# A change to a kernel

A Trainium2 kernel in Tile for eight cores. Each change is traced through the code before it is run; then its result is given, and at the end why.

## The inputs

From the reference program:

~~~python
kernel_name = 'mk_adaln_d1_jaxref_r8_d61b3a'
_drawn_inputs = setup_float32
def setup_float32(seed: int=0):
    np.random.seed(seed)
    _w = jnp.asarray
    def _L0_attn_setup():
        import jax, jax.numpy as jnp
        import numpy as np
        INFTY_APPROX = 1e+30
        ROTARY_BASE = 10000.0
        ATTN_SCALE = 1.0 / 128.0
        def rope(x):
            T, D = (x.shape[-2], x.shape[-1])
            half = D // 2
            pos = jnp.arange(T, dtype=jnp.float32)[:, None]
            freqs = jnp.power(ROTARY_BASE, -jnp.arange(half, dtype=jnp.float32) / half)[None, :]
            rad = pos * freqs
            cos = jnp.cos(rad).astype(x.dtype)
            sin = jnp.sin(rad).astype(x.dtype)
            even, odd = jnp.split(x, 2, axis=-1)
            r_even = even * cos - odd * sin
            r_odd = even * sin + odd * cos
            return jnp.concatenate([r_even, r_odd], axis=-1)
        key = jax.random.key(0)
        ks = jax.random.split(key, 5)
        B, T, M, H, D = (2, 256, 256, 16, 128)
        stddev = M ** (-0.5)
        return {'x': jax.random.normal(ks[0], (B, T, M), dtype=jnp.float32), 'wq': stddev * jax.random.normal(ks[1], (M, H, D), dtype=jnp.float32), 'wk': stddev * jax.random.normal(ks[2], (M, H, D), dtype=jnp.float32), 'wv': stddev * jax.random.normal(ks[3], (M, H, D), dtype=jnp.float32), 'wo': stddev * jax.random.normal(ks[4], (H, D, M), dtype=jnp.float32)}
    _L0_attn_in = _L0_attn_setup()
    def _L0_ffn_setup():
        import jax, jax.numpy as jnp
        import numpy as np
        B, S, H, E, K, I = (2, 128, 256, 32, 8, 96)
        key = jax.random.key(0)
        ks = jax.random.split(key, 5)
        scaled = lambda k, shp, fan: jax.random.normal(k, shp, jnp.float32) * fan ** (-0.5)
        return {'hidden_states': jax.random.normal(ks[0], (B, S, H), jnp.float32), 'router_w': scaled(ks[1], (E, H), H), 'w_gate': scaled(ks[2], (E, H, I), H), 'w_up': scaled(ks[3], (E, H, I), H), 'w_down': scaled(ks[4], (E, I, H), I)}
    _L0_ffn_in = _L0_ffn_setup()
    _L0_c = _w((lambda *s: np.random.randn(*s).astype(np.float32) * 0.05)(4, 256))
    _L0_wmod = _w((lambda *s: np.random.randn(*s).astype(np.float32) * 0.05)(256, 6 * 256) * 256 ** (-0.5))
    _d = {'L0_attn_x': _L0_attn_in['x'], 'L0_attn_wq': _L0_attn_in['wq'], 'L0_attn_wk': _L0_attn_in['wk'], 'L0_attn_wv': _L0_attn_in['wv'], 'L0_attn_wo': _L0_attn_in['wo'], 'L0_ffn_router_w': _L0_ffn_in['router_w'], 'L0_ffn_w_gate': _L0_ffn_in['w_gate'], 'L0_ffn_w_up': _L0_ffn_in['w_up'], 'L0_ffn_w_down': _L0_ffn_in['w_down'], 'L0_c': _L0_c, 'L0_wmod': _L0_wmod}
    _x0 = _d['L0_attn_x']
    _d['L0_attn_x'] = jax.random.normal(jax.random.fold_in(jax.random.key(0), 1), (4, 512, 256), dtype=_x0.dtype)
    del _x0
    return _d
def setup_float32(seed=0):
    import zlib
    import numpy as np
    out = dict(_drawn_inputs(seed))
    spreads = {}
    factors = {'L0_attn_wq': 7.871, 'L0_attn_wk': 7.798}
    for name, (base, spread) in spreads.items():
        noise = np.random.default_rng([zlib.crc32(name.encode()), seed]).standard_normal(out[name].shape)
        drawn = base * np.exp(spread * noise) if base else spread * noise
        out[name] = jnp.asarray(drawn.astype(out[name].dtype))
    for name, factor in factors.items():
        out[name] = (out[name] * factor).astype(out[name].dtype)
    return out
def setup_inputs():
    return {k: jnp.asarray(v).astype(jnp.bfloat16) for k, v in setup_float32(0).items()}
~~~

## The kernel

This version passes the check below.

~~~python
import numpy as np
import ml_dtypes
import concourse.bass as bass
import concourse.tile as tile
from concourse import mybir
from concourse.libnrt import (
    PhysicalAddress,
    get_dma_mask_from_physical,
    logical_to_physical_core_id,
)
BF = mybir.dt.bfloat16
F32 = mybir.dt.float32
AF = mybir.ActivationFunctionType
OP = mybir.AluOpType
ENG = mybir.EngineType
T, M, D, HL = 512, 256, 128, 8
E, I = 32, 96
NT = E * I // 128
def input_shard_spec():
    ab = ("core_a", "core_b")
    return {
        "L0_attn_x": (ab, None, None),
        "L0_attn_wq": (None, "hbm", None),
        "L0_attn_wk": (None, "hbm", None),
        "L0_attn_wv": (None, "hbm", None),
        "L0_attn_wo": ("hbm", None, None),
        "L0_c": (ab, None),
    }
def rope_tables():
    half = D // 2
    pos = np.arange(T, dtype=np.float32)[None, :]
    fr = np.power(np.float32(10000.0), -np.arange(half, dtype=np.float32) / half)[:, None]
    rad = pos * fr
    c, s = np.cos(rad), np.sin(rad)
    return np.concatenate([c, c], 0), np.concatenate([-s, s], 0)
def peer(arm, rank):
    lg = arm.logical - arm.logical % 8 + rank
    ph = logical_to_physical_core_id(lg, arm.node_id_4, trn_type="TRN2")
    return ph, PhysicalAddress.from_phys(ph)
def pick(mask, taken, n):
    free = mask & ~taken
    bits = [e for e in range(16) if free >> e & 1][:n]
    assert len(bits) == n, (hex(mask), hex(taken))
    return sum(1 << e for e in bits)
def kernel(tc, ins, outs):
    nc = tc.nc
    out = outs[0]
    x, wq, wk, wv = (ins["L0_attn_" + k] for k in ("x", "wq", "wk", "wv"))
    wo = ins["L0_attn_wo"]
    c, wmod, rw = ins["L0_c"], ins["L0_wmod"], ins["L0_ffn_router_w"]
    wg, wu, wd = (ins["L0_ffn_w_" + k] for k in ("gate", "up", "down"))
    cos_np, sin_np = rope_tables()
    cs_dram = nc.inline_tensor(np.stack([cos_np, sin_np], 1).astype(ml_dtypes.bfloat16), "rope_cs")
    id_dram = nc.inline_tensor(np.eye(128).astype(ml_dtypes.bfloat16), "ident_bf")
    wdr_t = nc.dram_tensor("w_bounce", [E, 256], BF)
    with (
        tc.sbuf_pool(name="const", bufs=1) as cp,
        tc.sbuf_pool(name="work", bufs=2) as wp,
        tc.sbuf_pool(name="deep", bufs=4) as dp,
        tc.psum_pool(name="ps", bufs=1) as pp,
    ):
        def bank(name, dtype=F32):
            n = 2 if name in ("a", "s") else 1
            return pp.tile([128, 512 if dtype == F32 else 1024], dtype, name=name, bufs=n)
        x_sb = cp.tile([128, 4, M], BF, name="x_sb")
        c_sb = cp.tile([128, 2], BF, name="c_sb")
        wm_sb = cp.tile([128, 2, 6 * M], BF, name="wm_sb")
        ident = cp.tile([128, 128], BF, name="ident")
        wqk_sb = cp.tile([128, 2, 2, HL * D], BF, name="wqk_sb")
        wv_sb = cp.tile([128, 2, HL * D], BF, name="wv_sb")
        cs_sb = cp.tile([128, 2, T], BF, name="cs_sb")
        wo_sb = cp.tile([128, HL, M], BF, name="wo_sb")
        xo_sb = cp.tile([128, 2, M], BF, name="xo_sb")
        rw_sb = cp.tile([32, M], BF, name="rw_sb")
        wg_sb = cp.tile([128, 2, E * I], BF, name="wg_sb")
        wu_sb = cp.tile([128, 2, E * I], BF, name="wu_sb")
        wd_sb = cp.tile([128, NT, M], BF, name="wd_sb")
        xr = x[0, :, :].rearrange("(t p) m -> p t m", p=128)
        wmr = wmod[:, :].rearrange("(k p) n -> p k n", p=128)
        wqr = [w[:, :, :].rearrange("(k p) h d -> p k (h d)", p=128) for w in (wq, wk)]
        wvr = wv[:, :, :].rearrange("(k p) h d -> p k (h d)", p=128)
        wdr = wd[:, :, :].rearrange("e i m -> (e i) m").rearrange("(t p) m -> p t m", p=128)
        def load_wqk(h0, h1):
            for i in range(2):
                nc.sync.dma_start(wqk_sb[:, i, :, h0 * D:h1 * D], wqr[i][:, :, h0 * D:h1 * D])
        def load_expert_in(g, w, w_sb):
            for k in range(2):
                nc.sync.dma_start(
                    w_sb[:, k, :].rearrange("p (e i) -> p e i", e=E)[:, g * 8:(g + 1) * 8, :],
                    w[g * 8:(g + 1) * 8, k * 128:(k + 1) * 128, :].rearrange("e p i -> p e i"),
                )
        def late_loads(h):
            if h == 0:
                nc.sync.dma_start(wv_sb[:, :, 512:], wvr[:, :, 512:])
                load_wqk(2, 4)
            elif h == 1:
                nc.sync.dma_start(wm_sb[:, :, 512:], wmr[:, :, 512:])
                load_wqk(4, 8)
            elif h == 2:
                nc.sync.dma_start(wo_sb[:], wo[:, :, :].rearrange("h d m -> d h m"))
                hbm = nc.sync.partition_id() % 2
                nc.sync.dma_start(
                    xo_sb[:], x[0, bass.ds(hbm * 256, 256), :].rearrange("(t p) m -> p t m", p=128))
                nc.sync.dma_start(rw_sb[:], rw[:, :])
            elif h < 7:
                load_expert_in(h - 3, wg, wg_sb)
                load_expert_in(h - 3, wu, wu_sb)
            else:
                for g in range(2):
                    nc.sync.dma_start(wd_sb[:, g * 12:(g + 1) * 12, :], wdr[:, g * 12:(g + 1) * 12, :])
        with tc.manual_schedule(engines={ENG.PE, ENG.Activation, ENG.DVE, ENG.Pool, ENG.SP}):
            nc.sync.dma_start(x_sb[:, 0:2, :], xr[:, 0:2, :])
            nc.scalar.dma_start(c_sb[:], c[0, :].rearrange("(k p) -> p k", p=128))
            nc.sync.dma_start(x_sb[:, 2:4, :], xr[:, 2:4, :])
            nc.scalar.dma_start(wm_sb[:, :, 0:512], wmr[:, :, 0:512])
            nc.sync.dma_start(ident[:], id_dram[:, :])
            load_wqk(0, 2)
            nc.sync.dma_start(cs_sb[:], cs_dram[:, :, :])
            nc.sync.dma_start(wv_sb[:, :, 0:512], wvr[:, :, 0:512])
            nc.scalar.preload_act_table_set("natural_log_exp_and_others")
            ones = cp.tile([128, 512], BF, name="ones")
            zeros = cp.tile([128, 128], BF, name="zeros")
            eps = cp.tile([128, 1], F32, name="eps")
            v_sb = cp.tile([128, 4, HL, 132], BF, name="v_sb")
            nc.vector.memset(zeros[:], 0.0)
            nc.vector.memset(ones[:], 1.0)
            nc.vector.memset(eps[:], 1e-5)
            og = cp.tile([128, 2, M], BF, name="og")
            gout = cp.tile([128, 2, 8, M], BF, name="gout")
            nc.gpsimd.memset(v_sb[:, :, :, 128:129], 1.0)
            nc.gpsimd.memset(gout[:], 0.0)
            with tc.collective(replica_groups=[list(range(8))], shared_outs=[og[:], gout[:]], sems=3) as cc:
                wacc = [bank("w0"), bank("w1")]
                def clear_wacc(stop):
                    for w in wacc:
                        nc.tensor.matmul(w[:], zeros[:], ones[:], start=True, stop=stop)
                for i in range(7):
                    clear_wacc(i < 6)
                def norm_scale(mv, rs):
                    nc.scalar.activation(rs, mv, AF.Ln, bias=eps[:])
                    nc.scalar.activation(rs, rs, AF.Exp, scale=-0.5)
                sc = cp.tile([128, 2], BF, name="sc")
                sc_bc = cp.tile([128, 2, 128], BF, name="sc_bc")
                ce = cp.tile([128, 2], F32, name="ce")
                st1 = cp.tile([128, 4, 6], F32, name="st1")
                mv1 = cp.tile([128, 4, 2], F32, name="mv1")
                rs1 = cp.tile([128, 4], F32, name="rs1")
                xn = cp.tile([128, 4, M], BF, name="xn")
                modT = cp.tile([128, 8], F32, name="modT")
                hT = cp.tile([128, 2, T], BF, name="hT")
                nc.scalar.activation(ce[:], c_sb[:], AF.Exp, scale=-1.0)
                for t in range(2):
                    nc.vector.bn_stats(st1[:, t, :], x_sb[:, t, :])
                for t in range(2):
                    nc.vector.bn_aggr(mv1[:, t, :], st1[:, t, :])
                norm_scale(mv1[:, 0:2, 1], rs1[:, 0:2])
                nc.vector.tensor_scalar_add(ce[:], ce[:], 1.0)
                nc.vector.reciprocal(ce[:], ce[:])
                nc.vector.tensor_mul(sc[:], c_sb[:], ce[:])
                for t in range(2, 4):
                    nc.vector.bn_stats(st1[:, t, :], x_sb[:, t, :])
                for t in range(2, 4):
                    nc.vector.bn_aggr(mv1[:, t, :], st1[:, t, :])
                norm_scale(mv1[:, 2:4, 1], rs1[:, 2:4])
                mps = bank("a")
                for j, ch in enumerate((0, 1, 2, 3)):
                    for k in range(2):
                        nc.tensor.matmul(mps[:, j:j + 1], wm_sb[:, k, ch * 128:(ch + 1) * 128],
                                         sc[:, k:k + 1], start=(k == 0), stop=(k == 1))
                for t, eng in ((0, nc.vector), (1, nc.gpsimd), (2, nc.vector), (3, nc.gpsimd)):
                    eng.tensor_scalar(xn[:, t, :], x_sb[:, t, :], mv1[:, t, 0:1], rs1[:, t:t + 1],
                                      OP.subtract, OP.mult)
                    if t == 0:
                        nc.vector.tensor_copy(modT[:, 0:2], mps[:, 0:2])
                        nc.vector.tensor_scalar_add(modT[:, 2:4], mps[:, 2:4], 1.0)
                tps = [bank(n, BF) for n in ("o0", "o1")]
                for t in range(4):
                    for k in range(2):
                        nc.tensor.transpose(tps[k][:, t * 128:(t + 1) * 128],
                                            xn[:, t, k * 128:(k + 1) * 128], ident[:])
                nc.vector.tensor_scalar(hT[:, 0, :], tps[0][:, 0:T], modT[:, 2:3], modT[:, 0:1],
                                        OP.mult, OP.add)
                nc.scalar.activation(hT[:, 1, :], tps[1][:, 0:T], AF.Identity, scale=modT[:, 3:4],
                                     bias=modT[:, 1:2])
                gab = cp.tile([128, 2, M], F32, name="gab")
                gb16 = cp.tile([128, M], BF, name="gb16")
                rwT = cp.tile([128, 2, E], BF, name="rwT")
                def second_modulation():
                    for k in range(2):
                        nc.vector.tensor_scalar_mul(sc_bc[:, k, :], ones[:, 0:128], sc[:, k:k + 1])
                    gps = bank("a")
                    for j, ch in enumerate((2, 5)):
                        for k in range(2):
                            nc.tensor.matmul(gps[:, j * M:(j + 1) * M], sc_bc[:, k, :],
                                             wm_sb[:, k, ch * M:(ch + 1) * M],
                                             start=(k == 0), stop=(k == 1))
                    gsg = cp.tile([128, 2 * M], F32, name="gsg")
                    gv = gab[:].rearrange("p a m -> p (a m)")
                    nc.vector.tensor_scalar(gsg[:], gps[:], 0.0, 2.0, OP.is_ge, OP.mult)
                    nc.vector.tensor_scalar_sub(gsg[:], gsg[:], 1.0)
                    nc.vector.tensor_mul(gv, gsg[:], gps[:])
                    nc.vector.scalar_tensor_tensor(gv, gv, 0.25, gsg[:], OP.max, OP.mult)
                    nc.vector.tensor_copy(gb16[:], gab[:, 0, :])
                def router_setup():
                    mps2 = bank("a")
                    for j, ch in enumerate((6, 7, 8, 9)):
                        for k in range(2):
                            nc.tensor.matmul(mps2[:, j:j + 1], wm_sb[:, k, ch * 128:(ch + 1) * 128],
                                             sc[:, k:k + 1], start=(k == 0), stop=(k == 1))
                    nc.vector.tensor_copy(modT[:, 4:6], mps2[:, 0:2])
                    nc.vector.tensor_scalar_add(modT[:, 6:8], mps2[:, 2:4], 1.0)
                    rps = bank("a", BF)
                    for k in range(2):
                        nc.tensor.transpose(rps[:, k * E:(k + 1) * E], rw_sb[:, k * 128:(k + 1) * 128],
                                            ident[0:32, 0:32])
                    nc.vector.tensor_copy(rwT[:].rearrange("p k e -> p (k e)"), rps[:, 0:2 * E])
                qkt, qst = {}, {}
                def proj(h, i):
                    if i == 0:
                        qkt[h] = wp.tile([128, 2, T], BF, name="qk", bufs=3)
                    ps = bank("a")
                    for k in range(2):
                        nc.tensor.matmul(ps[:], wqk_sb[:, i, k, h * 128:(h + 1) * 128], hT[:, k, :],
                                         start=(k == 0), stop=(k == 1))
                    nc.scalar.copy(qkt[h][:, i, :], ps[:])
                    if i == 1:
                        qs = qst[h] = wp.tile([128, 2, T], BF, name="qs", bufs=3)
                        nc.sync.dma_start(qs[0:64, :, :], qkt[h][64:128, :, :])
                        nc.sync.dma_start(qs[64:128, :, :], qkt[h][0:64, :, :])
                def rope(h):
                    qk, qs = qkt.pop(h), qst.pop(h)
                    qr = wp.tile([128, 2, T], BF, name="qr", bufs=3)
                    t2 = wp.tile([128, 2, T], BF, name="t2")
                    cb, sb = (cs_sb[:, i, :].unsqueeze(1).to_broadcast([128, 2, T]) for i in range(2))
                    nc.vector.tensor_mul(qr[:], qk[:], cb)
                    nc.vector.tensor_mul(t2[:], qs[:], sb)
                    nc.vector.tensor_add(qr[:], qr[:], t2[:])
                    return qr
                def values(n):
                    for t in range(4):
                        ps = bank("s") if t % 2 else bank("a")
                        for k in range(2):
                            nc.tensor.matmul(ps[:], hT[:, k, t * 128:(t + 1) * 128],
                                             wv_sb[:, k, n * 512:(n + 1) * 512],
                                             start=(k == 0), stop=(k == 1))
                        dst = v_sb[:, t, n * 4:(n + 1) * 4, 0:128]
                        src = ps[:].rearrange("p (h d) -> p h d", h=4)
                        if t % 2:
                            nc.vector.tensor_copy(dst, src)
                        else:
                            nc.scalar.copy(dst, src)
                OFF = (0, 512, 1024, 896)
                pts = {}
                def score(h, qr, part):
                    if part == 0:
                        pts[h] = wp.tile([128, 1280], BF, name="pT", bufs=3)
                    pT = pts[h]
                    s = bank("s")
                    q, k = qr[:, 0, :], qr[:, 1, :]
                    if part == 0:
                        nc.tensor.matmul(s[:], k[:, 0:128], q, start=True, stop=True)
                    elif part == 1:
                        nc.tensor.matmul(s[:, 0:384], k[:, 128:256], q[:, 128:], start=True, stop=True)
                        nc.tensor.matmul(s[:, 384:512], k[:, 384:512], q[:, 384:], start=True, stop=True)
                    else:
                        nc.tensor.matmul(s[:, 0:256], k[:, 256:384], q[:, 256:], start=True, stop=True)
                    n = 256 if part == 2 else 512
                    nc.scalar.activation(pT[:, part * 512:part * 512 + n], s[:, 0:n], AF.Exp, scale=1.0 / 128)
                    if part:
                        a = (pT[:, 0:1024].rearrange("p (a b) -> p a b", a=2)[:, :, 0:128] if part == 1
                             else pT[:, 896:1152].rearrange("p (a b) -> p a b", a=2))
                        nc.gpsimd.affine_select(a, a, [[0, 2], [1, 128]], OP.is_ge, 0.0, base=0,
                                                channel_multiplier=-1)
                rall = cp.tile([128, HL, 4], F32, name="rall")
                def attend(h):
                    pT = pts.pop(h)
                    on = wp.tile([128, 4, D], BF, name="on", bufs=2)
                    for g in range(2):
                        ps = bank(f"o{g}")
                        for t in (2 * g, 2 * g + 1):
                            for j in range(t + 1):
                                b = OFF[j] + (t - j) * 128
                                nc.tensor.matmul(ps[:, (t % 2) * 129:(t % 2 + 1) * 129], pT[:, b:b + 128],
                                                 v_sb[:, j, h, 0:129], start=(j == 0), stop=(j == t))
                        v = ps[:, 0:258].rearrange("p (t c) -> p t c", c=129)
                        r = rall[:, h, 2 * g:2 * g + 2]
                        nc.vector.reciprocal(r, v[:, :, 128])
                        nc.vector.tensor_mul(on[:, 2 * g:2 * g + 2, :], v[:, :, 0:D],
                                             r.unsqueeze(2).to_broadcast([128, 2, D]))
                    return on
                def flip(on):
                    ps = bank("a", BF)
                    for t in range(4):
                        nc.tensor.transpose(ps[:, t * 128:(t + 1) * 128], on[:, t, :], ident[:])
                    oT = wp.tile([128, T], BF, name="oT", bufs=2)
                    nc.scalar.copy(oT[:], ps[:, 0:T])
                    return oT
                def project_out(h, oT):
                    for t in range(4):
                        nc.tensor.matmul(wacc[t // 2][:, (t % 2) * M:(t % 2 + 1) * M],
                                         oT[:, t * 128:(t + 1) * 128], wo_sb[:, h, :],
                                         start=False, stop=(h == HL - 1 and t % 2 == 1))
                part = cp.tile([128, 4, M], BF, name="part")
                def drain_wacc():
                    nc.scalar.copy(part[:, 0:2, :].rearrange("p t m -> p (t m)"), wacc[0][:])
                    nc.vector.tensor_copy(part[:, 2:4, :].rearrange("p t m -> p (t m)"), wacc[1][:])
                for h in range(3):
                    for i in range(2):
                        proj(h, i)
                    late_loads(h)
                    if h < 2:
                        values(h)
                qrs, ons = {}, {}
                qrs[0] = rope(0)
                qrs[1] = rope(1)
                for h in range(HL + 2):
                    if h >= 2:
                        oT = flip(ons.pop(h - 2))
                    for i in range(3):
                        if h < HL:
                            score(h, qrs[h], i)
                        if h + 3 < HL and i < 2:
                            proj(h + 3, i)
                    if h + 3 < HL:
                        late_loads(h + 3)
                    if h + 2 < HL:
                        qrs[h + 2] = rope(h + 2)
                    if h == 0:
                        second_modulation()
                    if h == 5:
                        router_setup()
                    if 0 < h <= HL:
                        nc.gpsimd.tensor_mul(wo_sb[:, h - 1, :], wo_sb[:, h - 1, :], gb16[:])
                    if 1 <= h <= HL:
                        ons[h - 1] = attend(h - 1)
                    if h >= 2:
                        project_out(h - 2, oT)
                drain_wacc()
                for arm in tc.SwitchCoreId([ENG.Pool], n=512):
                    r = arm.logical % 8
                    ph, pa = peer(arm, r ^ 1)
                    m = pick(get_dma_mask_from_physical(arm.pa.phys, ph), 0, 16)
                    hf = (r ^ 1) % 2
                    cc.remote_dma_fused([bass.RemoteDMATransfer(
                        dma_engine_mask=m,
                        srcs=[part[:, 2 * hf:2 * hf + 2, :]],
                        dsts=[bass.Dst(og[:], rid=pa.rid, pnc=pa.pnc, write_sem=cc.sems[0].sem)],
                        alu_op=bass.HOSTGEN_ALU_COPY)])
                cc.wait_inc(cc.sems[0], 16, acquire=[og[:]])
                xs = cp.tile([128, 2, M], F32, name="xs")
                hv = nc.vector.partition_id() % 2
                nc.vector.tensor_add(xs[:], xo_sb[:], part[:, bass.ds(hv * 2, 2), :])
                for i in range(12):
                    nc.tensor.matmul(bank("a")[:], zeros[:], ones[:], start=True, stop=True)
                x1 = cp.tile([128, 2, M], F32, name="x1")
                xn2 = cp.tile([128, 2, M], BF, name="xn2")
                h2T = cp.tile([128, 2, 256], BF, name="h2T")
                wgt = cp.tile([128, 2, E], BF, name="wgt")
                wT = cp.tile([32, 256], BF, name="wT")
                st2 = cp.tile([128, 2, 6], F32, name="st2")
                mv2 = cp.tile([128, 2, 2], F32, name="mv2")
                rs2 = cp.tile([128, 2], F32, name="rs2")
                for t in range(2):
                    nc.vector.tensor_add(x1[:, t, :], xs[:, t, :], og[:, t, :])
                    nc.vector.bn_stats(st2[:, t, :], x1[:, t, :])
                    nc.vector.bn_aggr(mv2[:, t, :], st2[:, t, :])
                    norm_scale(mv2[:, t, 1:2], rs2[:, t:t + 1])
                for t in range(2):
                    nc.vector.tensor_scalar(xn2[:, t, :], x1[:, t, :], mv2[:, t, 0:1], rs2[:, t:t + 1],
                                            OP.subtract, OP.mult)
                tps = [bank("s", BF) for k in range(2)]
                for t in range(2):
                    for k in range(2):
                        nc.tensor.transpose(tps[k][:, t * 128:(t + 1) * 128],
                                            xn2[:, t, k * 128:(k + 1) * 128], ident[:])
                nc.vector.tensor_scalar(h2T[:, 0, :], tps[0][:, 0:256], modT[:, 6:7], modT[:, 4:5],
                                        OP.mult, OP.add)
                nc.scalar.activation(h2T[:, 1, :], tps[1][:, 0:256], AF.Identity, scale=modT[:, 7:8],
                                     bias=modT[:, 5:6])
                lps = bank("a")
                for t in range(2):
                    for k in range(2):
                        nc.tensor.matmul(lps[:, t * E:(t + 1) * E], h2T[:, k, t * 128:(t + 1) * 128],
                                         rwT[:, k, :], start=(k == 0), stop=(k == 1))
                lg = cp.tile([128, 2, E], F32, name="lg")
                m8 = cp.tile([128, 2, 8], F32, name="m8")
                ngm = cp.tile([128, 2], F32, name="ngm")
                ex = cp.tile([128, 2, E], F32, name="ex")
                mr = cp.tile([128, 2, E], F32, name="mr")
                sm = cp.tile([128, 2], F32, name="sm")
                nc.vector.tensor_copy(lg[:].rearrange("p t e -> p (t e)"), lps[:, 0:2 * E])
                for t in range(2):
                    nc.vector.max(m8[:, t, :], lg[:, t, :])
                    nc.vector.tensor_scalar_mul(ngm[:, t:t + 1], m8[:, t, 0:1], -1.0)
                    nc.scalar.activation(ex[:, t, :], lg[:, t, :], AF.Exp, bias=ngm[:, t:t + 1])
                for t in range(2):
                    nc.vector.match_replace(mr[:, t, :], m8[:, t, :], lg[:, t, :], -3e38)
                for t in range(2):
                    nc.vector.scalar_tensor_tensor(ex[:, t, :], mr[:, t, :], -2.9e38, ex[:, t, :], OP.is_lt,
                                                   OP.mult, accum_out=sm[:, t:t + 1])
                nc.vector.reciprocal(sm[:], sm[:])
                for t in range(2):
                    nc.vector.tensor_scalar_mul(wgt[:, t, :], ex[:, t, :], sm[:, t:t + 1])
                wbc = cp.tile([128, NT, 256], BF, name="wbc")
                def spread_weights():
                    wps = bank("a", BF)
                    for t in range(2):
                        nc.tensor.transpose(wps[0:32, t * 128:(t + 1) * 128], wgt[:, t, :], ident[:])
                    nc.vector.tensor_copy(wT[:], wps[0:32, 0:256])
                    nc.sync.dma_start(wdr_t[:, :], wT[:])
                    for (tt, p0, p1, e0) in ((0, 0, 96, 0), (0, 96, 128, 1), (1, 0, 64, 1), (1, 64, 128, 2),
                                             (2, 0, 32, 2), (2, 32, 128, 3)):
                        src = wdr_t[:, :].rearrange("(g e) n -> e g n", e=4)[e0]
                        nc.sync.dma_start(
                            wbc[p0:p1, :, :].rearrange("p (g t) n -> p t g n", t=3)[:, tt, :, :],
                            src.partition_broadcast(p1 - p0),
                        )
                y = cp.tile([128, 2, M], BF, name="y")
                LAG = 6
                hm = {}
                def gate_up(i):
                    g, u = [bank(n) for n in (("s", "s"), ("o0", "o1"), ("w0", "w1"))[i % 3]]
                    for w_sb, ps in ((wg_sb, g), (wu_sb, u)):
                        for s in range(2):
                            col = (2 * i + s) * 128
                            for k in range(2):
                                nc.tensor.matmul(ps[:, s * 256:(s + 1) * 256], w_sb[:, k, col:col + 128],
                                                 h2T[:, k, :], start=(k == 0), stop=(k == 1))
                    return g, u
                def activate(i, g, u):
                    sg = dp.tile([128, 512], BF, name="sg")
                    nc.scalar.activation(sg[:], g[:], AF.Silu)
                    hm[i] = cp.tile([128, 512], BF, name=f"hh{i}")
                    nc.vector.tensor_mul(hm[i][:], sg[:], u[:])
                def weigh(i):
                    nc.vector.tensor_mul(hm[i][:], hm[i][:],
                                         wbc[:, 2 * i:2 * i + 2, :].rearrange("p t n -> p (t n)"))
                def down(i, t):
                    for s in range(2):
                        nc.tensor.matmul(acc[t][:, 0:M], hm[i][:, s * 256 + t * 128:s * 256 + (t + 1) * 128],
                                         wd_sb[:, 2 * i + s, :],
                                         start=(i == 0 and s == 0), stop=(i == 11 and s == 1))
                gu = [gate_up(0), gate_up(1)]
                spread_weights()
                for i in range(2):
                    activate(i, *gu[i])
                acc = [bank("a") for t in range(2)]
                for i in range(2, 12):
                    gu = gate_up(i)
                    activate(i, *gu)
                    if i >= LAG:
                        weigh(i - LAG)
                        for t in range(2):
                            down(i - LAG, t)
                for i in range(12 - LAG, 12):
                    weigh(i)
                for t in range(2):
                    for i in range(12 - LAG, 12):
                        down(i, t)
                    tmp = wp.tile([128, M], F32, name="ytmp")
                    nc.vector.tensor_mul(tmp[:], acc[t][:, 0:M], gab[:, 1, :])
                    nc.vector.tensor_add(y[:, t, :], tmp[:], x1[:, t, :])
                    for arm in tc.SwitchCoreId([ENG.Pool], n=512):
                        r = arm.logical % 8
                        ph, pa = peer(arm, 0)
                        m = pick(get_dma_mask_from_physical(arm.pa.phys, ph), 0, 8)
                        cc.remote_dma_fused([bass.RemoteDMATransfer(
                            dma_engine_mask=m,
                            srcs=[y[:, t, :]],
                            dsts=[bass.Dst(gout[:, t, r, :], rid=pa.rid, pnc=pa.pnc,
                                           write_sem=cc.sems[1 + t].sem)],
                            alu_op=bass.HOSTGEN_ALU_COPY)])
                        if r == 0:
                            cc.wait_inc(cc.sems[1 + t], 64, acquire=[gout[:, t, :, :]])
                for t in range(2):
                    for b in range(2):
                        nc.sync.dma_start(
                            out[2 * b:2 * b + 2, :, :].rearrange("b (r t p) m -> t p (b r) m", r=2, p=128)[t],
                            gout[:, t, 4 * b:4 * b + 4, :],
                        )
~~~

## The check

Each version is built for the chip and then run in the instruction-level simulator with its race detector on. The run must end, and the outputs must be finite and agree with the reference within bounds. A version can fail by a data race, a semaphore race, a deadlock, NaN or inf, wrong values, a read of memory that it has not written, or a refusal by the build. The simulator fills memory that was never written with NaN and refuses most reads of bytes that still belong to an earlier tile. Tile gives a tile its slot at its first write; tiles of one tag take their slots in the order in which the code first writes them, while other ready work may be reordered; a deadlock over slots is found when the kernel is built.

## Change 1, to the kernel above

~~~diff
--- before.py
+++ after.py
@@ -72,42 +72,45 @@
         wo_sb = cp.tile([128, HL, M], BF, name="wo_sb")
         xo_sb = cp.tile([128, 2, M], BF, name="xo_sb")
         rw_sb = cp.tile([32, M], BF, name="rw_sb")
-        wg_sb = cp.tile([128, 2, E * I], BF, name="wg_sb")
-        wu_sb = cp.tile([128, 2, E * I], BF, name="wu_sb")
+        wg_sb = cp.tile([128, E, 2, I], BF, name="wg_sb")
+        wu_sb = cp.tile([128, E, 2, I], BF, name="wu_sb")
         wd_sb = cp.tile([128, NT, M], BF, name="wd_sb")
         xr = x[0, :, :].rearrange("(t p) m -> p t m", p=128)
         wmr = wmod[:, :].rearrange("(k p) n -> p k n", p=128)
         wqr = [w[:, :, :].rearrange("(k p) h d -> p k (h d)", p=128) for w in (wq, wk)]
         wvr = wv[:, :, :].rearrange("(k p) h d -> p k (h d)", p=128)
-        wdr = wd[:, :, :].rearrange("e i m -> (e i) m").rearrange("(t p) m -> p t m", p=128)
+        wdr = wd[:, :, :].rearrange("(g a) (c i) m -> a c i g m", a=4, c=3)
         def load_wqk(h0, h1):
             for i in range(2):
                 nc.sync.dma_start(wqk_sb[:, i, :, h0 * D:h1 * D], wqr[i][:, :, h0 * D:h1 * D])
-        def load_expert_in(g, w, w_sb):
-            for k in range(2):
+        def load_expert_in(g):
+            for w, w_sb in ((wg, wg_sb), (wu, wu_sb)):
                 nc.sync.dma_start(
-                    w_sb[:, k, :].rearrange("p (e i) -> p e i", e=E)[:, g * 8:(g + 1) * 8, :],
-                    w[g * 8:(g + 1) * 8, k * 128:(k + 1) * 128, :].rearrange("e p i -> p e i"),
+                    w_sb[:, g * 4:(g + 1) * 4, :, :].rearrange("p e k i -> p e (k i)"),
+                    w[g * 4:(g + 1) * 4, :, :].rearrange("e (p k) i -> p e (k i)", k=2),
                 )
         def late_loads(h):
             if h == 0:
-                nc.sync.dma_start(wv_sb[:, :, 512:], wvr[:, :, 512:])
-                load_wqk(2, 4)
+                load_wqk(4, 6)
             elif h == 1:
-                nc.sync.dma_start(wm_sb[:, :, 512:], wmr[:, :, 512:])
-                load_wqk(4, 8)
+                load_wqk(6, 8)
+                nc.sync.dma_start(wo_sb[:], wo[:, :, :].rearrange("h d m -> d h m"))
             elif h == 2:
-                nc.sync.dma_start(wo_sb[:], wo[:, :, :].rearrange("h d m -> d h m"))
                 hbm = nc.sync.partition_id() % 2
                 nc.sync.dma_start(
                     xo_sb[:], x[0, bass.ds(hbm * 256, 256), :].rearrange("(t p) m -> p t m", p=128))
                 nc.sync.dma_start(rw_sb[:], rw[:, :])
+                load_expert_in(0)
             elif h < 7:
-                load_expert_in(h - 3, wg, wg_sb)
-                load_expert_in(h - 3, wu, wu_sb)
+                load_expert_in(h - 2)
             else:
-                for g in range(2):
-                    nc.sync.dma_start(wd_sb[:, g * 12:(g + 1) * 12, :], wdr[:, g * 12:(g + 1) * 12, :])
+                for g in range(5, 8):
+                    load_expert_in(g)
+                for q in range(3):
+                    for a in range(4):
+                        nc.sync.dma_start(
+                            wd_sb[a * 32:(a + 1) * 32, :, :].rearrange("p (g c) m -> p c g m", c=3)[:, q, :, :],
+                            wdr[a, q])
         with tc.manual_schedule(engines={ENG.PE, ENG.Activation, ENG.DVE, ENG.Pool, ENG.SP}):
             nc.sync.dma_start(x_sb[:, 0:2, :], xr[:, 0:2, :])
             nc.scalar.dma_start(c_sb[:], c[0, :].rearrange("(k p) -> p k", p=128))
@@ -117,6 +120,9 @@
             load_wqk(0, 2)
             nc.sync.dma_start(cs_sb[:], cs_dram[:, :, :])
             nc.sync.dma_start(wv_sb[:, :, 0:512], wvr[:, :, 0:512])
+            load_wqk(2, 4)
+            nc.sync.dma_start(wv_sb[:, :, 512:], wvr[:, :, 512:])
+            nc.sync.dma_start(wm_sb[:, :, 512:], wmr[:, :, 512:])
             nc.scalar.preload_act_table_set("natural_log_exp_and_others")
             ones = cp.tile([128, 512], BF, name="ones")
             zeros = cp.tile([128, 128], BF, name="zeros")
@@ -140,7 +146,6 @@
                     nc.scalar.activation(rs, mv, AF.Ln, bias=eps[:])
                     nc.scalar.activation(rs, rs, AF.Exp, scale=-0.5)
                 sc = cp.tile([128, 2], BF, name="sc")
-                sc_bc = cp.tile([128, 2, 128], BF, name="sc_bc")
                 ce = cp.tile([128, 2], F32, name="ce")
                 st1 = cp.tile([128, 4, 6], F32, name="st1")
                 mv1 = cp.tile([128, 4, 2], F32, name="mv1")
@@ -167,7 +172,7 @@
                     for k in range(2):
                         nc.tensor.matmul(mps[:, j:j + 1], wm_sb[:, k, ch * 128:(ch + 1) * 128],
                                          sc[:, k:k + 1], start=(k == 0), stop=(k == 1))
-                for t, eng in ((0, nc.vector), (1, nc.gpsimd), (2, nc.vector), (3, nc.gpsimd)):
+                for t, eng in ((0, nc.vector), (1, nc.gpsimd), (2, nc.vector), (3, nc.vector)):
                     eng.tensor_scalar(xn[:, t, :], x_sb[:, t, :], mv1[:, t, 0:1], rs1[:, t:t + 1],
                                       OP.subtract, OP.mult)
                     if t == 0:
@@ -182,36 +187,41 @@
                                         OP.mult, OP.add)
                 nc.scalar.activation(hT[:, 1, :], tps[1][:, 0:T], AF.Identity, scale=modT[:, 3:4],
                                      bias=modT[:, 1:2])
-                gab = cp.tile([128, 2, M], F32, name="gab")
-                gb16 = cp.tile([128, M], BF, name="gb16")
+                gab = cp.tile([128, 2, M], BF, name="gab")
                 rwT = cp.tile([128, 2, E], BF, name="rwT")
                 def second_modulation():
-                    for k in range(2):
-                        nc.vector.tensor_scalar_mul(sc_bc[:, k, :], ones[:, 0:128], sc[:, k:k + 1])
                     gps = bank("a")
-                    for j, ch in enumerate((2, 5)):
+                    gc = cp.tile([128, 4], F32, name="gc")
+                    gs = cp.tile([128, 4], F32, name="gs")
+                    dg = cp.tile([128, 4, 128], BF, name="dg")
+                    for j, ch in enumerate((4, 5, 10, 11)):
                         for k in range(2):
-                            nc.tensor.matmul(gps[:, j * M:(j + 1) * M], sc_bc[:, k, :],
-                                             wm_sb[:, k, ch * M:(ch + 1) * M],
-                                             start=(k == 0), stop=(k == 1))
-                    gsg = cp.tile([128, 2 * M], F32, name="gsg")
-                    gv = gab[:].rearrange("p a m -> p (a m)")
-                    nc.vector.tensor_scalar(gsg[:], gps[:], 0.0, 2.0, OP.is_ge, OP.mult)
-                    nc.vector.tensor_scalar_sub(gsg[:], gsg[:], 1.0)
-                    nc.vector.tensor_mul(gv, gsg[:], gps[:])
-                    nc.vector.scalar_tensor_tensor(gv, gv, 0.25, gsg[:], OP.max, OP.mult)
-                    nc.vector.tensor_copy(gb16[:], gab[:, 0, :])
+                            nc.tensor.matmul(gps[:, j:j + 1], wm_sb[:, k, ch * 128:(ch + 1) * 128],
+                                             sc[:, k:k + 1], start=(k == 0), stop=(k == 1))
+                    nc.vector.tensor_copy(gc[:], gps[:, 0:4])
+                    nc.vector.tensor_scalar(gs[:], gc[:], 0.0, 2.0, OP.is_ge, OP.mult)
+                    nc.vector.tensor_scalar_sub(gs[:], gs[:], 1.0)
+                    nc.vector.tensor_mul(gc[:], gs[:], gc[:])
+                    nc.vector.scalar_tensor_tensor(gc[:], gc[:], 0.25, gs[:], OP.max, OP.mult)
+                    for j in range(4):
+                        nc.vector.tensor_scalar_mul(dg[:, j, :], ident[:], gc[:, j:j + 1])
+                    gps2 = bank("a")
+                    nc.tensor.matmul(gps2[:], ones[:, 0:128], dg[:].rearrange("p j n -> p (j n)"),
+                                     start=True, stop=True)
+                    nc.vector.tensor_copy(gab[:].rearrange("p a m -> p (a m)"), gps2[:])
                 def router_setup():
                     mps2 = bank("a")
-                    for j, ch in enumerate((6, 7, 8, 9)):
+                    for j in range(4):
                         for k in range(2):
-                            nc.tensor.matmul(mps2[:, j:j + 1], wm_sb[:, k, ch * 128:(ch + 1) * 128],
+                            wsl = wm_sb[:, k, (3 + j // 2) * M:(4 + j // 2) * M]
+                            nc.tensor.matmul(mps2[:, j:j + 1],
+                                             wsl.rearrange("p (a b) -> p b a", b=2)[:, j % 2, :],
                                              sc[:, k:k + 1], start=(k == 0), stop=(k == 1))
                     nc.vector.tensor_copy(modT[:, 4:6], mps2[:, 0:2])
                     nc.vector.tensor_scalar_add(modT[:, 6:8], mps2[:, 2:4], 1.0)
                     rps = bank("a", BF)
                     for k in range(2):
-                        nc.tensor.transpose(rps[:, k * E:(k + 1) * E], rw_sb[:, k * 128:(k + 1) * 128],
+                        nc.tensor.transpose(rps[:, k * E:(k + 1) * E], rw_sb[:].rearrange("p (a b) -> p b a", b=2)[:, k, :],
                                             ident[0:32, 0:32])
                     nc.vector.tensor_copy(rwT[:].rearrange("p k e -> p (k e)"), rps[:, 0:2 * E])
                 qkt, qst = {}, {}
@@ -304,15 +314,19 @@
                 def drain_wacc():
                     nc.scalar.copy(part[:, 0:2, :].rearrange("p t m -> p (t m)"), wacc[0][:])
                     nc.vector.tensor_copy(part[:, 2:4, :].rearrange("p t m -> p (t m)"), wacc[1][:])
-                for h in range(3):
+                qrs, ons = {}, {}
+                for h in range(2):
                     for i in range(2):
                         proj(h, i)
                     late_loads(h)
-                    if h < 2:
-                        values(h)
-                qrs, ons = {}, {}
+                values(0)
                 qrs[0] = rope(0)
+                for i in range(2):
+                    proj(2, i)
+                late_loads(2)
+                values(1)
                 qrs[1] = rope(1)
+                second_modulation()
                 for h in range(HL + 2):
                     if h >= 2:
                         oT = flip(ons.pop(h - 2))
@@ -325,12 +339,10 @@
                         late_loads(h + 3)
                     if h + 2 < HL:
                         qrs[h + 2] = rope(h + 2)
-                    if h == 0:
-                        second_modulation()
                     if h == 5:
                         router_setup()
                     if 0 < h <= HL:
-                        nc.gpsimd.tensor_mul(wo_sb[:, h - 1, :], wo_sb[:, h - 1, :], gb16[:])
+                        nc.gpsimd.tensor_mul(wo_sb[:, h - 1, :], wo_sb[:, h - 1, :], gab[:, 0, :])
                     if 1 <= h <= HL:
                         ons[h - 1] = attend(h - 1)
                     if h >= 2:
@@ -372,7 +384,7 @@
                 for t in range(2):
                     for k in range(2):
                         nc.tensor.transpose(tps[k][:, t * 128:(t + 1) * 128],
-                                            xn2[:, t, k * 128:(k + 1) * 128], ident[:])
+                                            xn2[:, t, :].rearrange("p (a b) -> p b a", b=2)[:, k, :], ident[:])
                 nc.vector.tensor_scalar(h2T[:, 0, :], tps[0][:, 0:256], modT[:, 6:7], modT[:, 4:5],
                                         OP.mult, OP.add)
                 nc.scalar.activation(h2T[:, 1, :], tps[1][:, 0:256], AF.Identity, scale=modT[:, 7:8],
@@ -401,20 +413,17 @@
                 nc.vector.reciprocal(sm[:], sm[:])
                 for t in range(2):
                     nc.vector.tensor_scalar_mul(wgt[:, t, :], ex[:, t, :], sm[:, t:t + 1])
-                wbc = cp.tile([128, NT, 256], BF, name="wbc")
+                wbc = cp.tile([128, NT // 3, 256], BF, name="wbc")
                 def spread_weights():
                     wps = bank("a", BF)
                     for t in range(2):
                         nc.tensor.transpose(wps[0:32, t * 128:(t + 1) * 128], wgt[:, t, :], ident[:])
                     nc.vector.tensor_copy(wT[:], wps[0:32, 0:256])
                     nc.sync.dma_start(wdr_t[:, :], wT[:])
-                    for (tt, p0, p1, e0) in ((0, 0, 96, 0), (0, 96, 128, 1), (1, 0, 64, 1), (1, 64, 128, 2),
-                                             (2, 0, 32, 2), (2, 32, 128, 3)):
-                        src = wdr_t[:, :].rearrange("(g e) n -> e g n", e=4)[e0]
+                    for a in range(4):
                         nc.sync.dma_start(
-                            wbc[p0:p1, :, :].rearrange("p (g t) n -> p t g n", t=3)[:, tt, :, :],
-                            src.partition_broadcast(p1 - p0),
-                        )
+                            wbc[a * 32:(a + 1) * 32, :, :],
+                            wdr_t[:, :].rearrange("(g a) n -> a g n", a=4)[a].partition_broadcast(32))
                 y = cp.tile([128, 2, M], BF, name="y")
                 LAG = 6
                 hm = {}
@@ -422,9 +431,9 @@
                     g, u = [bank(n) for n in (("s", "s"), ("o0", "o1"), ("w0", "w1"))[i % 3]]
                     for w_sb, ps in ((wg_sb, g), (wu_sb, u)):
                         for s in range(2):
-                            col = (2 * i + s) * 128
+                            e, q = (2 * i + s) // 3 * 4, (2 * i + s) % 3 * 32
                             for k in range(2):
-                                nc.tensor.matmul(ps[:, s * 256:(s + 1) * 256], w_sb[:, k, col:col + 128],
+                                nc.tensor.matmul(ps[:, s * 256:(s + 1) * 256], w_sb[:, e:e + 4, k, q:q + 32],
                                                  h2T[:, k, :], start=(k == 0), stop=(k == 1))
                     return g, u
                 def activate(i, g, u):
@@ -433,8 +442,11 @@
                     hm[i] = cp.tile([128, 512], BF, name=f"hh{i}")
                     nc.vector.tensor_mul(hm[i][:], sg[:], u[:])
                 def weigh(i):
-                    nc.vector.tensor_mul(hm[i][:], hm[i][:],
-                                         wbc[:, 2 * i:2 * i + 2, :].rearrange("p t n -> p (t n)"))
+                    g0, g1 = 2 * i // 3, (2 * i + 1) // 3
+                    wv = (wbc[:, g0:g0 + 2, :] if g1 > g0
+                          else wbc[:, g0, :].unsqueeze(1).to_broadcast([128, 2, 256]))
+                    hv = hm[i][:].rearrange("p (s n) -> p s n", s=2)
+                    nc.vector.tensor_mul(hv, hv, wv)
                 def down(i, t):
                     for s in range(2):
                         nc.tensor.matmul(acc[t][:, 0:M], hm[i][:, s * 256 + t * 128:s * 256 + (t + 1) * 128],
@@ -447,9 +459,10 @@
                 acc = [bank("a") for t in range(2)]
                 for i in range(2, 12):
                     gu = gate_up(i)
+                    if i >= LAG:
+                        weigh(i - LAG)
                     activate(i, *gu)
                     if i >= LAG:
-                        weigh(i - LAG)
                         for t in range(2):
                             down(i - LAG, t)
                 for i in range(12 - LAG, 12):
~~~

### Trace

1. Hunks in order.
- `wg_sb`/`wu_sb` become `[128, E, 2, I]`; `wdr` and the loaders are reindexed; late loads move.
- Three loads (heads 2-3, upper `wv`, upper `wm`) move ahead of the collective.
- `sc_bc` goes; `xn` t=3 moves from Pool to DVE.
- `gab` becomes BF, `gb16` goes; `second_modulation` uses `gc`, `gs`, `dg` and two banks of tag "a".
- `router_setup` and the `xn2` transposes take step-2 columns.
- The prologue is reordered and `second_modulation` comes before the main loop.
- `wbc` shrinks to 8 groups; `spread_weights`, `gate_up` and `weigh` are reindexed; `weigh` precedes `activate`.

2. Does every load happen before its use? Start: heads 0-1 and 2-3. `late_loads(0)`: 4-5; `(1)`: 6-7 and `wo`. `proj(2)` and `proj(3)` read 2-3, `proj(4)` runs at h=1 of the main loop, `proj(7)` at h=4. All are written earlier in code. `values(1)` reads `wv_sb[:, :, 512:]`, now loaded at the start. Main-loop calls are `late_loads(3..7)`: expert groups 1,2,3,4, then 5,6,7 and `wd`; group 0 came with `late_loads(2)`. Eight groups of 4 make 32 experts, none missing.

3. Expert input layout. Source `"e (p k) i -> p e (k i)", k=2`: k has step 96 and i step 1, so (k i) is a run of 192. Destination `"p e k i -> p e (k i)"` is also contiguous. Hence `w_sb[p,e,k,i] = w[e, 2p+k, i]`. The contraction row for k is now model column 2p+k, so `h2T[:, k, :]` has to carry columns 2p+k. The transpose reads `"p (a b) -> p b a", b=2` at k: column 2a+k goes to partition a. That agrees.

4. Do the modulation and router follow? j=0,1 read `wm_sb` columns 768..1023 at step 2, offset j; j=2,3 read 1024..1279. The old chunks 6,7 and 8,9 cover the same two ranges. `modT[:, 4+k]` is the shift for 2p+k, and `modT[:, 6+k]` the scale plus 1. `h2T` k=0 uses 6 and 4, k=1 uses 7 and 5. `rw_sb` is split the same way, so `rwT[p,k,e] = rw[e,2p+k]`. The logits contract matching rows.

5. Intermediate order. Tile n = 2i+s. `e, q = n // 3 * 4, n % 3 * 32`. n=0: e=0, q=0. n=11: e=12, q=64. n=23: e=28, q=64. The stationary slice `[e:e+4, k, q:q+32]` has shape [128,4,32], 128 columns, with output partition a*32+i for expert e+a, inner q+i. Later dims are steps inside the partition, which the Trainium skill's SBUF page allows. Both element steps are small (192 and 1).

6. `wd`: `wdr[a,q]` is [32,8,256] over i,g,m, and the destination `[:, q, :, :]` of `"p (g c) m -> p c g m"` is [32,8,256]. So `wd_sb[a*32+i, 3g+c, m] = wd[4g+a, 32c+i, m]`. For n=11: g=3, c=2, expert 12+a, inner 64+i, the same rows as step 5. The twelve DMAs cover four partition ranges times three c, so all bytes are written.

7. Router weights. `wdr_t` `"(g a) n -> a g n", a=4` at a gives [8,256], and the broadcast gives [32,8,256], the shape of `wbc[a*32:(a+1)*32]`. Partition a*32+i, group g holds the weight of expert 4g+a. All 128 partitions are covered. The reads follow the bounce write of `wT` through the same DRAM tensor, which Tile's dependency tracking orders.

8. `weigh`: i=0: g0=0, g1=0, broadcast. i=1: tiles 2,3, groups 0,1, slice 0:2. i=5: tiles 10,11, both 3. i=11: tiles 22,23, both 7. i=10: 20,21 give 6,7, slice 6:8, in range. Local names `wv` and `hv` sit inside the function; the outer ones are untouched. Moving `weigh(i-6)` ahead of `activate(i)` needs only `hm[i-6]`, made six trips earlier, and `wbc`. `down` still follows it. `hh{i}` tiles have separate names, so no slot is awaited.

9. `second_modulation`: chunks 4,5 are columns 512..767, the old chunk 2 of width 256; 10,11 are 1280..1535, the old 5. Each column runs k=0 with start, then k=1, before the next column begins. The start for column j+1 clears bits of the bank but not data, and column j is already complete; the Trainium skill's PSUM page says the clear touches bits only. The sign is ±1, then |x|, then max 0.25, times sign: the same function. In-place DVE ops have the same shapes and element order.

10. `dg[:, j, :] = ident * gc[:, j]` is a diagonal. `ones[:,0:128]` transposed against it gives every output row `gc[n,j]` at column j*128+n, 512 fp32, exactly one bank. j=0,1 fill `gab[:,0]` and 2,3 `gab[:,1]`. Rounding to bf16 touches the attention gate as before and now the FFN gate too, a relative error below half a percent on one term. Small.

11. Is there a cycle on the slots of tag "a"? PE order is proj 0,1; values 0; proj 2; values 1; gps; gps2; score 0. gps needs the slot of the `values(1)` t=0 tile, released by an ACT copy. gps2 needs t=2's slot, also an ACT copy, and `dg` from DVE. DVE before that runs `values` copies and `rope(0)`, `rope(1)`, which need `qs` DMAs from heads 0,1, issued after ACT copies of finished projections. No line there depends on gps2. `proj(3)` later takes gps's slot, freed by `tensor_copy(gc...)`. "qk" and "qs" have three slots; head 3 takes head 0's after `rope(0)`, already issued. No cycle.

12. Who writes `gab` before Pool reads it? DVE, before the loop; the first product is at h=1, and `wo_sb` is loaded by `late_loads(1)`. `project_out(0)` at h=2 follows. `sc_bc` and `gb16` have no remaining readers. `xn` t=3 on DVE reads `mv1` and `rs1` made earlier, and PE transposes it afterwards.

13. Space: `wbc` drops from 12288 to 4096 bytes per partition, `gsg`, `gb16` and `sc_bc` go, and `dg` adds 1024. PSUM tags are unchanged. Semaphores and remote transfers are untouched. Operands of the new DVE ops start at partition 0, and no new Pool operand is in PSUM.

14. Weighing: no fault was found. The riskiest new access is the three-dimensional stationary operand `w_sb[:, e:e+4, k, q:q+32]`; its order is closed by `wdr[a, q]` into partitions a*32, and 4*32=128 matches the output partitions. A builder objection to its shape is the residual risk. A pass is expected.

Verdict before the run: it passes the check (chance of passing: 88 in 100).

### Result

The version was refused by the build.

~~~text
AssertionError: matmul: the stationary operand (lhsT) lowers to [[6144, 128], [192, 4], [1, 32]], which must be a [K, M] pattern with exactly one free dimension (got 3 dims including the partition dim); slice or rearrange lhsT so its free dims merge (the compiler back end: "RHS AP can only have one free dimension")
~~~

## Trying a fix

The message refuses a matmul's `lhsT` of `[[6144, 128], [192, 4], [1, 32]]`. It comes from `gate_up`, where the change reads `w_sb[:, e:e + 4, k, q:q + 32]` from a `[128, E, 2, I]` tile: 6144 is `E * 2 * I`, 192 is the expert step `2 * I`, and 32 inner rows are taken from each of 4 experts. As 32 steps of 1 do not reach 192, the two free dims cannot merge. The repair tried here supplies 128 columns at one step. With k outside the experts, the expert step is 96 = 3 * 32, so taking inner rows 3i+c gives one dim of step 3 in the order a*32+i. The load then goes per k, and `wdr` must split inner rows as `(i c)` too. The step-2 operand of `router_setup` already has one free dim.

~~~diff
--- before.py
+++ after.py
@@ -73,6 +73,6 @@
         xo_sb = cp.tile([128, 2, M], BF, name="xo_sb")
         rw_sb = cp.tile([32, M], BF, name="rw_sb")
-        wg_sb = cp.tile([128, E, 2, I], BF, name="wg_sb")
-        wu_sb = cp.tile([128, E, 2, I], BF, name="wu_sb")
+        wg_sb = cp.tile([128, 2, E * I], BF, name="wg_sb")
+        wu_sb = cp.tile([128, 2, E * I], BF, name="wu_sb")
         wd_sb = cp.tile([128, NT, M], BF, name="wd_sb")
         xr = x[0, :, :].rearrange("(t p) m -> p t m", p=128)
@@ -80,5 +80,5 @@
         wqr = [w[:, :, :].rearrange("(k p) h d -> p k (h d)", p=128) for w in (wq, wk)]
         wvr = wv[:, :, :].rearrange("(k p) h d -> p k (h d)", p=128)
-        wdr = wd[:, :, :].rearrange("(g a) (c i) m -> a c i g m", a=4, c=3)
+        wdr = wd[:, :, :].rearrange("(g a) (i c) m -> a c i g m", a=4, c=3)
         def load_wqk(h0, h1):
             for i in range(2):
@@ -86,8 +86,9 @@
         def load_expert_in(g):
             for w, w_sb in ((wg, wg_sb), (wu, wu_sb)):
-                nc.sync.dma_start(
-                    w_sb[:, g * 4:(g + 1) * 4, :, :].rearrange("p e k i -> p e (k i)"),
-                    w[g * 4:(g + 1) * 4, :, :].rearrange("e (p k) i -> p e (k i)", k=2),
-                )
+                for k in range(2):
+                    nc.sync.dma_start(
+                        w_sb[:, k, :].rearrange("p (e i) -> p e i", e=E)[:, g * 4:(g + 1) * 4, :],
+                        w[g * 4:(g + 1) * 4, :, :].rearrange("e (p k) i -> k p e i", k=2)[k],
+                    )
         def late_loads(h):
             if h == 0:
@@ -432,7 +433,8 @@
                     for w_sb, ps in ((wg_sb, g), (wu_sb, u)):
                         for s in range(2):
-                            e, q = (2 * i + s) // 3 * 4, (2 * i + s) % 3 * 32
+                            e, q = (2 * i + s) // 3 * 4, (2 * i + s) % 3
                             for k in range(2):
-                                nc.tensor.matmul(ps[:, s * 256:(s + 1) * 256], w_sb[:, e:e + 4, k, q:q + 32],
+                                wsl = w_sb[:, k, e * I:(e + 4) * I].rearrange("p (n c) -> p c n", c=3)
+                                nc.tensor.matmul(ps[:, s * 256:(s + 1) * 256], wsl[:, q, :],
                                                  h2T[:, k, :], start=(k == 0), stop=(k == 1))
                     return g, u
~~~

The operand lowers to `[[6144, 128], [3, 128]]`, one free dim. Column a*32+i is inner row 3i+c of expert 4g+a; `wdr[a, q]` puts the same row on that partition, and `wbc` depends only on the expert. Both tiles keep 12288 bytes per partition. Expert-input DMAs rise from 16 to 32, each with three dims as in the original. The remaining risk is a fault later in the code that the refusal hid, such as the weight broadcast. Chance of passing: 86 in 100.

The patched version passed the check.

The run confirms that the step-3 operand builds and that the new row order gives right values in the simulator; it was not run on a chip. The patch cures the fault for the check. The grouping of hidden rows by 32, the small `wbc` and the 2p+k split stay. Given up is one load per weight and group in runs of 192 elements: now there are two, in runs of 96.

## Why change 1 failed

The rule is the one that the build's message states: the stationary operand of a plain matmul (one without `perf_mode=DoubleRow`) has exactly one free dimension, so the dims after the partition must merge into a single step and count. A total of 128 columns is not enough. Before the change, `w_sb[:, k, col:col + 128]` met the rule because k stood outside the experts and the slice was one contiguous run. Every `gate_up` call of the changed kernel has the refused form.

On a chip. The build refuses this version, so no program exists and nothing reaches a chip.

The trace in hindsight. Step 5 let the fault through. It wrote the shape `[128,4,32]` for the stationary slice and closed it with "Later dims are steps inside the partition, which the Trainium skill's SBUF page allows." That rule settles which partition the later dims address, not how many free dims this operand may have. The steps 192 and 1 were noted, but not whether 4 runs at step 192 merge with 32 at step 1.

The passing kernel gave a warning sign: each matmul `lhsT` in it, such as `wm_sb[:, k, ch * 128:(ch + 1) * 128]` or `pT[:, b:b + 128]`, is a single run. The step-2 slices of `router_setup` keep one free dimension, and they stand unchanged in the patched version.

Step 14 named this operand as the riskiest access and a builder objection as the residual risk. The grounds it gave for passing, the partition order and `4*32=128`, do not show that the free dims merge. The index arithmetic of steps 3 to 7 agrees with the code, but it could not decide the case.

To carry over. When a change alters the layout or the slice of a matmul's stationary operand, write the slice as [step, count] pairs and check that its free dims merge into one: the outer step must equal the inner step times the inner count.
